# A change to a kernel

A Trainium2 kernel in raw Bass. Each change is traced through the code before it is run; then its result is given, and at the end why.

## The inputs

From the reference program:

~~~python
kernel_name = 'mk_decoder_postln_d2_seqx_r4_1d9c9b'
~~~

The reference program's inputs, by name, type and shape:

~~~text
x: float32 [4, 512, 256]
ctx_1024: float32 [4, 512, 256]
L0_attn_W_in: float32 [256, 256]
L0_attn_b_in: float32 [256]
L0_attn_W_lam: float32 [256, 256]
L0_attn_b_lam: float32 [256]
L0_attn_W_gate: float32 [256, 256]
L0_attn_b_gate: float32 [256]
L0_attn_W_out: float32 [256, 256]
L0_attn_b_out: float32 [256]
L0_attn_gamma: float32 [256]
L0_attn_beta: float32 [256]
L0_xattn_W_ih: float32 [1024, 512]
L0_xattn_W_hh: float32 [1024, 256]
L0_xattn_b_ih: float32 [1024]
L0_xattn_b_hh: float32 [1024]
L0_xattn_Wq: float32 [256, 256]
L0_xattn_Wout: float32 [256, 512]
L0_xattn_b_out: float32 [256]
L0_ffn_router_w: float32 [256, 8]
L0_ffn_router_b: float32 [8]
L0_ffn_we_gate: float32 [8, 256, 256]
L0_ffn_we_up: float32 [8, 256, 256]
L0_ffn_we_down: float32 [8, 256, 256]
L1_attn_x_r: float32 [256]
L1_attn_x_w: float32 [256]
L1_attn_x_k: float32 [256]
L1_attn_x_v: float32 [256]
L1_attn_x_a: float32 [256]
L1_attn_x_g: float32 [256]
L1_attn_k_k: float32 [256]
L1_attn_k_a: float32 [256]
L1_attn_r_k: float32 [16, 16]
L1_attn_W_r: float32 [256, 256]
L1_attn_W_k: float32 [256, 256]
L1_attn_W_v: float32 [256, 256]
L1_attn_W_o: float32 [256, 256]
L1_attn_w_lora_a: float32 [256, 64]
L1_attn_w_lora_b: float32 [64, 256]
L1_attn_w_lora_bias: float32 [256]
L1_attn_a_lora_a: float32 [256, 64]
L1_attn_a_lora_b: float32 [64, 256]
L1_attn_a_lora_bias: float32 [256]
L1_attn_g_lora_a: float32 [256, 128]
L1_attn_g_lora_b: float32 [128, 256]
L1_attn_g_lora_bias: float32 [256]
L1_attn_gn_weight: float32 [256]
L1_attn_gn_bias: float32 [256]
L1_xattn_Wq: float32 [256, 256]
L1_xattn_bq: float32 [256]
L1_xattn_Wk: float32 [256, 256]
L1_xattn_bk: float32 [256]
L1_xattn_Wv: float32 [256, 256]
L1_xattn_bv: float32 [256]
L1_ffn_gate_w: float32 [4, 256]
L1_ffn_eg: float32 [4, 688, 256]
L1_ffn_eu: float32 [4, 688, 256]
L1_ffn_ed: float32 [4, 256, 688]
L1_ffn_sg: float32 [688, 256]
L1_ffn_su: float32 [688, 256]
L1_ffn_sd: float32 [256, 688]
~~~

## The kernel

This version passes the check below. Parts that the changes do not touch are left out, as marked.

~~~python
import math
from contextlib import ExitStack
import numpy as np
import concourse.bass as bass
from concourse import mybir
F32 = mybir.dt.float32
F32R = mybir.dt.float32r
ALU = mybir.AluOpType
ACT = mybir.ActivationFunctionType
AX_X = mybir.AxisListType.X
AX_XY = mybir.AxisListType.XY
P = 128
BATCH, SEQ, DIM = 4, 512, 256
KC = DIM // P
TOK = BATCH * SEQ
NB = 512
BLOCKS = TOK // NB
QUARTERS = 4
STRIP = P // QUARTERS
SHIFT = BATCH
LN_EPS = 1e-5
class Scope:
    def __init__(self, nc):
        self.nc = nc
        self.stack = ExitStack()
        self.running = ExitStack()
        self.sems = []
# ... lines 28 to 42 left out
    def sb(self, name, shape, dtype=F32):
        return self.stack.enter_context(self.nc.sbuf_tensor(name, shape, dtype))
    def ps(self, name, shape):
        return self.stack.enter_context(self.nc.psum_tensor(name, shape, F32))
    def sem(self, name):
        self.sems.append(self.stack.enter_context(self.nc.semaphore(name)))
        return self.sems[-1]
    def block(self):
        return self.running.enter_context(self.nc.Block())
def over_chunks(ap, n=KC):
    return ap.unsqueeze(1).to_broadcast([ap.shape[0], n, ap.shape[1]])
class LayerNorm:
    def __init__(self, s, name, mean_ps, var_ps, width=NB):
# ... lines 56 to 59 left out
        self.y_ready = s.sem(f"{name}_y_ready")
# ... lines 61 to 66 left out
    def mean(self, pe, n, y, ones):
        pe.wait_ge(self.y_ready, n + 1)
        for k in range(KC):
            mm = pe.matmul(self.mean_ps, ones, y(k), start=(k == 0), stop=(k == KC - 1))
        mm.then_inc(self.mean_ready, 1)
    def deviation(self, dve, n, y):
        dve.wait_ge(self.mean_ready, n + 1)
        dve.tensor_tensor(self.d[:, :, :], y, over_chunks(self.mean_ps), ALU.subtract)\
           .then_inc(self.d_ready, 1)
    def squares(self, act, n):
        act.wait_ge(self.d_ready, n + 1)
        act.activation(self.sq[:, :, :], self.d[:, :, :], ACT.Square).then_inc(self.sq_ready, 1)
    def variance(self, pe, n, ones):
        pe.wait_ge(self.sq_ready, n + 1)
        for k in range(KC):
            mm = pe.matmul(self.var_ps, ones, self.sq[:, k, :], start=(k == 0), stop=(k == KC - 1))
        mm.then_inc(self.var_ready, 1)
    def root(self, act, n, eps):
        act.wait_ge(self.var_ready, n + 1)
        act.activation(self.rstd[:, :], self.var_ps, ACT.Sqrt, bias=eps).then_inc(self.std_ready, 1)
    def result(self, dve, n, out):
        dve.wait_ge(self.std_ready, n + 1)
        dve.reciprocal(self.rstd[:, :], self.rstd[:, :]).then_inc(self.rstd_ready, 1)
        dve.wait_ge(self.rstd_ready, n + 1)
        return dve.tensor_tensor(out, self.d[:, :, :], over_chunks(self.rstd[:, :]), ALU.mult)
# ... lines 92 to 98 left out
        gate = s.sb("rec_gate", [P, KC, NB])
# ... lines 100 to 105 left out
        gate_ps = s.ps("rec_gate_ps", [P, KC, NB])
# ... lines 107 to 111 left out
        loaded = s.sem("rec_loaded")
        proj_ready = {m: s.sem(f"rec_{m}_ready") for m in ("in", "gate", "lam")}
        kept = {m: s.sem(f"rec_{m}_kept") for m in ("in", "gate", "lam")}
# ... lines 115 to 120 left out
        LOADS = 10
# ... lines 122 to 139 left out
            def output(i):
                pe.wait_ge(hg_ready, i + 1)
                for o in range(KC):
                    for k in range(KC):
                        mm = pe.matmul(out_ps[:, o, :], w["out"][:, k, o * P:(o + 1) * P], hg[:, k, :],
                                       start=(k == 0), stop=(k == KC - 1))
                mm.then_inc(out_ready, 1)
# ... lines 147 to 247 left out
SRC = 512
# ... lines 249 to 251 left out
TILES = TOK // P
GATE_W = GATES * HID
HALF_W = 3 * STRIP
SPACE = 4
ROWS = SPACE * (BATCH - 1) + 1
PAD = SPACE
# ... lines 258 to 267 left out
def attention_lstm_phase(nc, d, g, next_weights):
    xg_dram = nc.dram_tensor("xg_rows", [XROWS, GATE_W], F32, kind="Internal").ap()
    with Scope(nc) as s:
# ... lines 271 to 275 left out
        ident = s.sb("lstm_ident", [P, P])
# ... lines 277 to 407 left out
        with Scope(nc) as q:
# ... lines 409 to 485 left out
            def _(sp):
                def load_x(t, u):
                    sp.dma_start(xg[0:BATCH, u, :], xg_dram[bass.ds(t * BATCH, BATCH), :]).then_inc(xg_loaded[u], 16)
# ... lines 489 to 495 stand in the diff
                        t = i * UNROLL + u
# ... lines 497 to 501 left out
            def _(pe):
# ... lines 503 to 722 left out
def norm_phase(nc, g, name, load=None, out=None):
    QT = NB // QUARTERS
    with Scope(nc) as s:
# ... lines 726 to 737 left out
        spread = s.sem(f"{name}_spread")
        x_done = s.sem(f"{name}_x_done")
# ... lines 740 to 784 left out
            def squares(i):
                act.wait_ge(d_ready, i + 1)
                act.activation(sq[:, i, :, :], d[:, i, :, :], ACT.Square).then_inc(sq_ready, 1)
# ... lines 788 to 794 left out
        def _(dve):
            def deviation(i):
                dve.wait_ge(mean_ready, i + 1)
                dve.tensor_tensor(d[:, i, :, :], x_cols(i), over_chunks(mean_ps[:, i, :]), ALU.subtract).then_inc(d_ready, 1)
            def result(i):
                dve.wait_ge(spread, i + 1)
                dve.tensor_tensor(x_cols(i), d[:, i, :, :], over_chunks(rstd_ps[:, i % 2, :]), ALU.mult).then_inc(x_done, 1)
# ... lines 802 to 809 left out
            result(BLOCKS - 1)
# ... lines 811 to 818 stand in the diff
        self.logits = s.sb(f"{name}_logits", [P, TB, E])
        self.expo = s.sb(f"{name}_expo", [P, TB, E])
        self.above = s.sb(f"{name}_above", [P, TB, E, E])
        self.same = s.sb(f"{name}_same", [P, TB, E, E])
        self.before = s.sb(f"{name}_before", [P, E, E])
# ... lines 824 to 830 stand in the diff
        self.logits_turned = s.sem(f"{name}_logits_turned")
# ... lines 832 to 836 left out
        self.weight_rows_ready = s.sem(f"{name}_weight_rows_ready")
        self.STEPS = 14 if softmax_first else 10
    def gpsimd(self, pool):
        pool.memset(self.before[:, :, :], 0.0).then_inc(self.filled, 1)
        pool.wait_ge(self.filled, 1)
        for e in range(1, self.n):
            ins = pool.memset(self.before[:, e, 0:e], 1.0)
        ins.then_inc(self.filled, 1)
    def sum_logits(self, pe, n, w, x):
        for k in range(KC):
            mm = pe.matmul(self.rows_ps, w[:, k, :], x(k), start=(k == 0), stop=(k == KC - 1))
        mm.then_inc(self.logit_rows_summed, 1)
    def turn_logits(self, pe, n, ident):
        pe.wait_ge(self.logit_rows_ready, n + 1)
        for c in range(TB):
            mm = pe.matmul(self.cols_ps[:, c, :], self.logit_rows[:, c * P:(c + 1) * P],
                           ident[0:self.n, 0:self.n], start=True, stop=True)
        mm.then_inc(self.logits_turned, 1)
    def turn_weights(self, pe, n, ident):
        pe.wait_ge(self.weights_ready, n + 1)
        for c in range(TB):
            mm = pe.matmul(self.rows_ps[:, c * P:(c + 1) * P], self.weights[:, c, :], ident, start=True, stop=True)
        mm.then_inc(self.weights_turned, 1)
# ... lines 860 to 870 stand in the diff
            at[0] += 1
            ins.then_inc(self.step, 1)
            dve.wait_ge(self.step, n * self.STEPS + at[0])
        def spread(ap):
            return ap.unsqueeze(2).to_broadcast([P, TB, E])
# ... lines 876 to 906 left out
    def __init__(self, name, routed, shared, inner, softmax_first):
        self.name, self.routed, self.softmax_first, self.inner = name, routed, softmax_first, inner
        self.order = [routed] * shared + list(range(routed))
        self.chunks = -(-inner // P)
        self.rows = -(-inner // self.chunks)
        self.last_rows = inner - (self.chunks - 1) * self.rows
    def rows_of(self, c):
        return self.rows if c < self.chunks - 1 else self.last_rows
class RawWeights:
    LOADS = 4
    def __init__(self, s, d, x):
        self.d, self.x = d, x
        self.gu = s.sb(f"{x.name}_raw_gu", [P, 2, 2, KC * x.inner])
        self.down = s.sb(f"{x.name}_raw_down", [P, 2, x.chunks * DIM])
        self.loaded = [s.sem(f"{x.name}_raw_loaded{n}") for n in range(2)]
    def load(self, sp, ei):
# ... lines 923 to 927 left out
        down = self.d[f"{x.name}_w_down"][e]
        kept = self.down[:, buf, :].rearrange("p (c n) -> p c n", c=x.chunks)
# ... lines 930 to 935 stand in the diff
    NP = 2 * IC
    HI, LO = range(2)
    with Scope(nc) as s:
        w_router = s.sb(f"{x.name}_w_router", [P, KC, E])
        b_router = s.sb(f"{x.name}_b_router", [E, 1])
        pick = s.sb(f"{x.name}_pick", [E, E, P])
        ident = s.sb(f"{x.name}_ident", [P, P])
        loaded = s.sem(f"{x.name}_loaded")
        LOADS = 4 if f"{x.name}_b_router" in d else 3
        def load(sp):
            sp.dma_start(w_router[:, :, :], d[f"{x.name}_w_router"]).then_inc(loaded, 16)
            sp.dma_start(pick[:, :, :], d["pick"][0:E, 0:E, :]).then_inc(loaded, 16)
            sp.dma_start(ident[:, :], d["ident"]).then_inc(loaded, 16)
            if LOADS == 4:
                sp.dma_start(b_router[:, :], d[f"{x.name}_b_router"]).then_inc(loaded, 16)
# ... lines 951 to 954 left out
        gu = s.sb(f"{x.name}_gu", [P, 2, NB])
        gu_in = s.sb(f"{x.name}_gu_in", [P, 2, 2, NB], F32R)
        spread = s.sb(f"{x.name}_spread", [P, NB])
        part = s.sb(f"{x.name}_part", [P, KC, NB])
        gate_ps = s.ps(f"{x.name}_gate_ps", [P, 2, NB])
        up_ps = s.ps(f"{x.name}_up_ps", [P, 2, NB])
        down_ps = s.ps(f"{x.name}_down_ps", [P, KC, NB])
        aux_ps = s.ps(f"{x.name}_aux_ps", [P, 2, NB])
# ... lines 963 to 968 left out
        gate_ready = s.sem(f"{x.name}_gate_ready")
        up_ready = s.sem(f"{x.name}_up_ready")
        silu_ready = s.sem(f"{x.name}_silu_ready")
        gu_ready = s.sem(f"{x.name}_gu_ready")
# ... lines 973 to 975 left out
        spread_ready = s.sem(f"{x.name}_spread_ready")
        down_ready = s.sem(f"{x.name}_down_ready")
        down_used = s.sem(f"{x.name}_down_used")
        x_done = s.sem(f"{x.name}_x_done")
        router = Router(s, f"{x.name}_router", E, x.softmax_first, aux_ps[0:E, 0, :],
                        aux_ps[:, 1, 0:TB * E].rearrange("p (c e) -> p c e", e=E))
# ... lines 982 to 986 left out
        def weighted(ei):
            return x.order[ei] < E
# ... lines 989 to 1198 left out
HEADS, HD = 16, 16
HALF = HD // 2
LORA = 64
LORA_G = 128
STEPS = P // BATCH
UNIT_KEY, DECAY, RECV, B_IN, KEY, VALUE = range(6)
VK_STEPS = 16
SA, OUT = range(2)
# ... lines 1207 to 1212 stand in the diff
    return ap.unsqueeze(2).to_broadcast([P, HEADS, HD])
# ... lines 1214 to 1221 stand in the diff
        wa_g = s.sb("rw_wa_g", [P, KC, LORA_G])
        wb = {m: s.sb(f"rw_wb_{m}", [n, DIM]) for m, n in (("w", LORA), ("a", LORA), ("g", LORA_G))}
        w_o = s.sb("rw_w_o", [P, KC, DIM])
        rows = s.sb("rw_rows", [P, 8, DIM])
        W_BIAS, A_BIAS, G_BIAS, K_K, K_A, R_K, GN_W, GN_B = range(8)
# ... lines 1227 to 1234 stand in the diff
            for m in "wa":
                sp.dma_start(wa[m][:, OWN, :, :], d[f"rw_wa_{m}"]).then_inc(loaded, 16)
            sp.dma_start(wa_g[:, :, :], d["rw_wa_g"]).then_inc(loaded, 16)
            for m in "wag":
                sp.dma_start(wb[m][:, :], d[f"rw_wb_{m}"]).then_inc(loaded, 16)
            sp.dma_start(w_o[:, :, :], d["rw_w_o"]).then_inc(loaded, 16)
# ... lines 1241 to 1247 stand in the diff
        lora_w = s.sb("rw_lora_w", [LORA, P])
        lora_a = s.sb("rw_lora_a", [LORA, P])
        lora_g = s.sb("rw_lora_g", [P, P])
        sig = s.sb("rw_sig", [P, 2, DIM])
        k = s.sb("rw_k", [P, DIM])
        kk = s.sb("rw_kk", [P, DIM])
# ... lines 1254 to 1259 left out
        gate = s.sb("rw_gate", [P, 2, DIM])
        bonus = s.sb("rw_bonus", [P, 2, DIM])
        sc = s.sb("rw_sc", [P, 2, SCAN_IN - 1, STEPS + 1, HD])
        sc_value = s.sb("rw_sc_value", [P, 2, STEPS, HALF])
        vk = s.sb("rw_vk", [P, VK_STEPS, HALF, HD])
        state = s.sb("rw_state", [P, 2, HALF, HD])
        terms = s.sb("rw_terms", [P, 3, HALF, HD])
        sums = s.sb("rw_sums", [P, 2, 2, HALF, STEPS])
        sab = s.sb("rw_sab", [P, HALF, HD])
        kept = s.sb("rw_kept", [P, HALF, HD])
        o = s.sb("rw_o", [P, DIM])
        mean = s.sb("rw_mean", [P, HEADS])
        dev = s.sb("rw_dev", [P, DIM])
        dev_sq = s.sb("rw_dev_sq", [P, DIM])
# ... lines 1274 to 1288 stand in the diff
        rkv_ready = s.sem("rw_rkv_ready")
# ... lines 1290 to 1293 left out
        g_ready = s.sem("rw_g_ready")
        zeroed = s.sem("rw_zeroed")
        sig_ready = s.sem("rw_sig_ready")
        decay_ready = s.sem("rw_decay_ready")
        rv_ready = s.sem("rw_rv_ready")
        kk_ready = s.sem("rw_kk_ready")
# ... lines 1300 to 1310 left out
        bonus_ready = s.sem("rw_bonus_ready")
        kv_turned = s.sem("rw_kv_turned")
        q_turned = s.sem("rw_q_turned")
        gate_ready = s.sem("rw_gate_ready")
        vk_ready = s.sem("rw_vk_ready")
        terms_ready = s.sem("rw_terms_ready")
        sums_ready = s.sem("rw_sums_ready")
        recv_carried = s.sem("rw_recv_carried")
        sab_ready = s.sem("rw_sab_ready")
        state_ready = s.sem("rw_state_ready")
# ... lines 1321 to 1329 left out
        affine = s.sem("rw_affine")
        gated_ready = s.sem("rw_gated_ready")
        gated_turned = s.sem("rw_gated_turned")
        o_col_ready = s.sem("rw_o_col_ready")
# ... lines 1334 to 1345 stand in the diff
        def by_batch(ap):
            return ap.rearrange("p k (b t) -> p k b t", b=BATCH)
        @block.tensor
        def _(pe):
            def sums(out, lhs, rhs):
                for part in (OWN, LAST):
                    for k in range(KC):
                        mm = pe.matmul(out, lhs(part, k), rhs(part, k), start=(part == OWN and k == 0),
                                       stop=(part == LAST and k == KC - 1))
# ... lines 1355 to 1409 stand in the diff
                act.activation(lora_w[:, :], col_ps[0:LORA, 2, :], ACT.Tanh).then_inc(inner_ready, 1)
                act.wait_ge(rkv_ready, m + 1)
                act.copy(q[:, RECV, :], rv_ps[:, 0, :])
                act.copy(q[:, VALUE, :], rv_ps[:, 1, :]).then_inc(rv_ready, 1)
# ... lines 1414 to 1419 stand in the diff
                act.activation(sig[:, :, :], wa_ps[:, :, :], ACT.Sigmoid).then_inc(sig_ready, 1)
                act.wait_ge(sig_ready, m + 1)
                act.mul(q[:, DECAY, :], sig[:, 0, :], math.exp(-0.5)).then_inc(decay_ready, 1)
            def project_norm(m):
                act.wait_ge(kk_floored, m + 1)
# ... lines 1425 to 1434 stand in the diff
                act.wait_ge(var_ready, c + 1)
                act.activation(var[:, :], var[:, :], ACT.Sqrt, scale=1.0 / HD, bias=g.eps[:, :]).then_inc(std_ready, 1)
# ... lines 1437 to 1461 stand in the diff
        def _(pool):
            def output_dev(c):
                pool.wait_ge(mean_ready, c + 1)
                pool.tensor_tensor(heads(dev[:, :]), heads(o[:, :]), per_head(mean[:, :]), ALU.subtract).then_inc(dev_ready, 1)
            def output_gate(c, parity):
                pool.wait_ge(std_inverse, c + 1)
                pool.tensor_tensor(heads(dev[:, :]), heads(dev[:, :]), per_head(var[:, :]), ALU.mult).then_inc(normed, 1)
                pool.wait_ge(normed, c + 1)
                steps = ((dev, dev, rows[:, GN_W, :], ALU.mult), (dev, dev, rows[:, GN_B, :], ALU.add),
                         (dev, dev, bonus[:, parity, :], ALU.add), (gated, dev, gate[:, parity, :], ALU.mult))
                for n, (out, a, b, op) in enumerate(steps):
                    ins = pool.tensor_tensor(out[:, :], a[:, :], b, op)
                    if n < len(steps) - 1:
                        ins.then_inc(affine, 1)
# ... lines 1476 to 1490 left out
            def project_unit_key(m):
                pool.wait_ge(kk_inverse, m + 1)
                pool.tensor_tensor(heads(q[:, UNIT_KEY, :]), heads(kk[:, :]), per_head(kk_norm[:, :]), ALU.mult).then_inc(unit_key_ready, 1)
                pool.wait_ge(unit_key_ready, m + 1)
                pool.tensor_tensor(q[:, B_IN, :], q[:, UNIT_KEY, :], sig[:, 1, :], ALU.mult).then_inc(b_in_ready, 1)
            def project_bonus(m, parity):
# ... lines 1497 to 1513 stand in the diff
            pool.wait_ge(w_mixed, 1)
# ... lines 1515 to 1521 stand in the diff
        def _(dve):
            def turn_blocks(parity, n):
                rows_of = q[:, n, :].rearrange("p (h j) -> p j h", j=HD).unsqueeze(2).to_broadcast([P, HD, 2, HEADS])
                late = 1 if n == RECV else 0
# ... lines 1526 to 1560 left out
            def output(t, c, parity):
# ... lines 1562 to 1568 left out
                elif t == 14:
                    dve.wait_ge(dev_sq_ready, c + 1)
                    dve.tensor_reduce(var[:, :], heads(dev_sq[:, :]), AX_X, ALU.add).then_inc(var_ready, 1)
# ... lines 1572 to 1574 left out
                elif t == 31:
# ... lines 1576 to 1607 stand in the diff
                dve.tensor_tensor(vk[:, :, :, :],
                                  sc_value[:, parity, steps, :].unsqueeze(3)
                                  .to_broadcast([P, VK_STEPS, HALF, HD]),
                                  each_row(sc[:, parity, KEY, steps, :]), ALU.mult).then_inc(vk_ready, 1)
            def last_sums():
                dve.wait_ge(state_ready, TILES * STEPS + 1)
                dve.tensor_tensor(terms[:, RECV, :, :], state[:, 0, :, :], each_row(sc[:, 1, RECV, STEPS, :]), ALU.mult)\
                   .then_inc(terms_ready, 1)
# ... lines 1616 to 1640 stand in the diff
QC = SEQ // P
SCALE = float(DIM) ** -0.5
def cross_attention_phase(nc, d, g, next_weights):
    with Scope(nc) as s:
        w = {m: s.sb(f"ca_w_{m}", [P, KC, DIM]) for m in ("q", "k", "v")}
        b = {m: s.sb(f"ca_b_{m}", [P, KC]) for m in ("q", "k", "v")}
        ident = s.sb("ca_ident", [P, P])
# ... lines 1648 to 1651 left out
        k_ = s.sb("ca_k", [P, KC, SRC])
# ... lines 1653 to 1657 left out
        loaded = s.sem("ca_loaded")
        LOADS = 8
        def load(sp):
            sp.dma_start(ctx_all[:, :, :], d["ctxT"]).then_inc(loaded, 16)
            for m in ("q", "k", "v"):
                sp.dma_start(w[m][:, :, :], d[f"ca_w_{m}"]).then_inc(loaded, 16)
                sp.dma_start(b[m][:, :], d[f"ca_b_{m}"]).then_inc(loaded, 16)
            sp.dma_start(ident[:, :], d["ident"]).then_inc(loaded, 16)
# ... lines 1666 to 1806 left out
MIXTURE0 = Experts("mix", routed=8, shared=0, inner=256, softmax_first=False)
# ... lines 1808 to 1810 left out
def decoder_program(nc, d):
    with Scope(nc) as s:
        g = Shared()
        g.xT = s.sb("xT", [P, KC, SHIFT + TOK])
        g.mean_mat = s.sb("mean_mat", [P, P])
        g.spread = s.sb("spread", [P, QUARTERS, P])
# ... lines 1817 to 1829 stand in the diff
            mixture_phase(nc, d, g, MIXTURE1, raw)
# ... lines 1831 to 1898 left out
    pick = np.zeros((most, most, P), np.float32)
    pick[np.arange(most), np.arange(most)] = 1
# ... lines 1901 to 1915 left out
~~~

## The check

Each version is built for the chip and then run in the instruction-level simulator with its race detector on. The run must end, and the outputs must be finite and agree with the reference within bounds. A version can fail by a data race, a semaphore race, a deadlock, NaN or inf, wrong values, a read of memory that it has not written, or a refusal by the build. The simulator fills memory that was never written with NaN and refuses most reads of bytes that still belong to an earlier tile.

## Change 1, to the kernel above

~~~diff
--- before.py
+++ after.py
@@ -489,7 +489,7 @@
                 sp.wait_ge(xg_zeroed, 1)
                 for u in range(UNROLL):
                     load_x(u, u)
-                for ei in range(2):
+                for ei in range(len(next_weights.x.order)):
                     next_weights.load(sp, ei)
                 with sp.Fori(0, SEQ // UNROLL) as i:
                     for u in range(UNROLL):
@@ -811,8 +811,9 @@
 TOP = 2
 TB = NB // P
 class Router:
-    def __init__(self, s, name, experts, softmax_first, rows_ps, cols_ps):
+    def __init__(self, s, name, experts, softmax_first, rows_ps, cols_ps, kept_blocks=BLOCKS):
         E = self.n = experts
+        self.kept_blocks = kept_blocks
         self.softmax_first = softmax_first
         self.rows_ps, self.cols_ps = rows_ps, cols_ps
         self.logit_rows = s.sb(f"{name}_logit_rows", [E, NB])
@@ -824,7 +825,7 @@
         self.rank = s.sb(f"{name}_rank", [P, TB, E])
         self.total = s.sb(f"{name}_total", [P, TB])
         self.weights = s.sb(f"{name}_weights", [P, TB, E])
-        self.weight_rows = s.sb(f"{name}_weight_rows", [E, TOK])
+        self.weight_rows = s.sb(f"{name}_weight_rows", [E, kept_blocks * NB])
         self.filled = s.sem(f"{name}_filled")
         self.logit_rows_summed = s.sem(f"{name}_logit_rows_summed")
         self.logit_rows_ready = s.sem(f"{name}_logit_rows_ready")
@@ -860,11 +861,16 @@
     def keep_logits(self, act, n, bias):
         act.wait_ge(self.logit_rows_summed, n + 1)
         act.activation(self.logit_rows[:, :], self.rows_ps, ACT.Identity, bias=bias).then_inc(self.logit_rows_ready, 1)
-    def keep_weights(self, act, n):
+    def keep_expo(self, act, n):
         act.wait_ge(self.shifted, n + 1)
         act.activation(self.expo[:, :, :], self.expo[:, :, :], ACT.Exp).then_inc(self.expo_ready, 1)
+    def keep_rows(self, act, n):
+        at = bass.ds(n * NB, NB) if self.kept_blocks == BLOCKS else slice(0, NB)
         act.wait_ge(self.weights_turned, n + 1)
-        act.copy(self.weight_rows[:, bass.ds(n * NB, NB)], self.rows_ps).then_inc(self.weight_rows_ready, 1)
+        act.copy(self.weight_rows[:, at], self.rows_ps).then_inc(self.weight_rows_ready, 1)
+    def keep_weights(self, act, n):
+        self.keep_expo(act, n)
+        self.keep_rows(act, n)
     def vector(self, dve, n):
         E, at = self.n, [0]
         def then(ins):
@@ -930,6 +936,23 @@
         sp.dma_start(kept[0:x.rows, 0:x.chunks - 1, :], down[0:full, :].rearrange("(c p) n -> p c n", p=x.rows))\
           .then_inc(self.loaded[buf], 16)
         sp.dma_start(kept[0:x.last_rows, x.chunks - 1, :], down[full:x.inner, :]).then_inc(self.loaded[buf], 16)
+class ResidentWeights:
+    LOADS = 3
+    def __init__(self, s, d, x):
+        assert x.last_rows == x.rows == P
+        self.d, self.x = d, x
+        self.gu = s.sb(f"{x.name}_gu", [P, len(x.order), 2, KC * x.inner])
+        self.down = s.sb(f"{x.name}_down", [P, len(x.order), x.chunks, DIM])
+        self.loaded = s.sem(f"{x.name}_weights_loaded")
+    def load(self, sp, ei):
+        x, e = self.x, self.x.order[ei]
+        for m, name in enumerate(("gate", "up")):
+            sp.dma_start(self.gu[:, ei, m, :].rearrange("p (k n) -> p k n", k=KC), self.d[f"{x.name}_w_{name}"][e])\
+              .then_inc(self.loaded, 16)
+        sp.dma_start(self.down[:, ei, :, :], self.d[f"{x.name}_w_down"][e].rearrange("(c p) n -> p c n", p=P))\
+          .then_inc(self.loaded, 16)
+    def all_loaded(self):
+        return 16 * self.LOADS * len(self.x.order)
 def mixture_phase(nc, d, g, x, raw):
     E, IC, INNER = x.routed, x.chunks, x.inner
     PAIRS = BLOCKS // 2
@@ -1207,6 +1230,7 @@
 SCAN_IN = 6
 MIXES = "rwkva"
 OWN, LAST = range(2)
+SLOTS = 4
 def heads(ap):
     return ap.rearrange("p (h j) -> p h j", j=HD)
 def per_head(ap):
@@ -1214,8 +1238,14 @@
 def each_row(ap):
     shape = list(ap.shape)
     return ap.unsqueeze(len(shape) - 1).to_broadcast([*shape[:-1], HALF, HD])
-def rwkv_phase(nc, d, g):
+def mixture_rwkv_phase(nc, d, g, x_, weights):
+    E, IC, INNER = x_.routed, x_.chunks, x_.inner
+    CHUNKS = IC * len(x_.order)
+    assert x_.order == list(range(E))
     with Scope(nc) as s:
+        w_router = s.sb("mix_w_router", [P, KC, E])
+        b_router = s.sb("mix_b_router", [E, 1])
+        pick = s.sb("mix_pick", [E, E, P])
         mix_w = s.sb("rw_mix_w", [P, len(MIXES), KC])
         w = {m: s.sb(f"rw_w_{m}", [P, 2, KC, DIM]) for m in ("r", "k", "v", "kk")}
         wa = {m: s.sb(f"rw_wa_{m}", [P, 2, KC, LORA]) for m in "wa"}
@@ -1227,8 +1257,11 @@
         less_k_a = s.sb("rw_less_k_a", [P, DIM])
         ident = s.sb("rw_ident", [P, P])
         loaded = s.sem("rw_loaded")
-        LOADS = 1 + 3 + 3 + 3 + 1 + 8 + 1
+        LOADS = 1 + 3 + 3 + 3 + 1 + 8 + 1 + 3
         def load(sp):
+            sp.dma_start(w_router[:, :, :], d["mix_w_router"]).then_inc(loaded, 16)
+            sp.dma_start(b_router[:, :], d["mix_b_router"]).then_inc(loaded, 16)
+            sp.dma_start(pick[:, :, :], d["pick"][0:E, 0:E, :]).then_inc(loaded, 16)
             sp.dma_start(mix_w[:, :, :], d["rw_mix_w"]).then_inc(loaded, 16)
             for m in "rkv":
                 sp.dma_start(w[m][:, OWN, :, :], d[f"rw_w_{m}"]).then_inc(loaded, 16)
@@ -1241,7 +1274,7 @@
             for n, m in enumerate(("w_bias", "a_bias", "g_bias", "k_k", "k_a", "r_k", "gn_w", "gn_b")):
                 sp.dma_start(rows[:, n, :], d[f"rw_{m}"].partition_broadcast(P)).then_inc(loaded, 16)
             sp.dma_start(ident[:, :], d["ident"]).then_inc(loaded, 16)
-        norm_phase(nc, g, "ln_mixture0", load)
+        norm_phase(nc, g, "mix_ln", load)
         first = s.sb("rw_first", [P, P])
         x_in = s.sb("rw_x_in", [P, 2, KC, P])
         r_col = s.sb("rw_r_col", [P, KC, P])
@@ -1274,15 +1307,35 @@
         var = s.sb("rw_var", [P, HEADS])
         gated = s.sb("rw_gated", [P, DIM])
         o_col = s.sb("rw_o_col", [P, KC, P])
-        rv_ps = s.ps("rw_rv_ps", [P, 2, DIM])
-        k_ps = s.ps("rw_k_ps", [P, 2, DIM])
-        wa_ps = s.ps("rw_wa_ps", [P, 2, DIM])
-        g_ps = s.ps("rw_g_ps", [P, NB])
-        col_ps = s.ps("rw_col_ps", [P, 4, P])
-        lg_ps = s.ps("rw_lg_ps", [P, NB])
-        o_col_ps = s.ps("rw_o_col_ps", [P, KC, P])
-        y_ps = s.ps("rw_y_ps", [P, KC, P])
+        gu = s.sb("mix_gated", [P, 2, NB])
+        gw = s.sb("mix_weighted", [P, 2, NB])
+        gate_ps = s.ps("mix_gate_ps", [P, NB])
+        up_ps = s.ps("mix_up_ps", [P, NB])
+        down_ps = s.ps("mix_down_ps", [P, KC, NB])
+        aux_ps = s.ps("mix_aux_ps", [P, NB])
+        bank_a = s.ps("rw_bank_a", [P, NB])
+        bank_b = s.ps("rw_bank_b", [P, 2, DIM])
+        bank_c = s.ps("rw_bank_c", [P, 2, DIM])
+        col_ps = bank_a[:, :].rearrange("p (a n) -> p a n", a=4)
+        o_col_ps = bank_a[:, 0:KC * P].rearrange("p (a n) -> p a n", a=KC)
+        y_ps = bank_a[:, KC * P:].rearrange("p (a n) -> p a n", a=KC)
+        lg_ps = bank_a
+        k_ps = wa_ps = bank_b
+        rv_ps = bank_c
+        g_ps = bank_c[:, 0, :]
+        router = Router(s, "mix_router", E, x_.softmax_first, aux_ps[0:E, :],
+                        aux_ps[:, 0:TB * E].rearrange("p (c e) -> p c e", e=E), kept_blocks=1)
+        ln = LayerNorm(s, "mix_out_ln", gate_ps[:, :], up_ps[:, :])
+        mix_gate_ready = s.sem("mix_gate_ready")
+        mix_up_ready = s.sem("mix_up_ready")
+        silu_ready = s.sem("mix_silu_ready")
+        gu_ready = s.sem("mix_gu_ready")
+        spread_ready = s.sem("mix_spread_ready")
+        gw_ready = s.sem("mix_gw_ready")
+        down_ready = s.sem("mix_down_ready")
+        ln_done = s.sem("mix_ln_done")
         w_step = s.sem("rw_w_step")
+        w_own = s.sem("rw_w_own")
         w_mixed = s.sem("rw_w_mixed")
         x_copied = s.sem("rw_x_copied")
         cols_ready = s.sem("rw_cols_ready")
@@ -1334,12 +1387,13 @@
         y_ready = s.sem("rw_y_ready")
         x_done = s.sem("rw_x_done")
         block = s.block()
-        def tiles(engine, tile):
-            tile(0, 0, True, False)
-            with engine.Fori(0, TILES // 2 - 1) as i:
-                for u in (1, 2):
-                    tile(2 * i + u, u % 2, True, True)
-            tile(TILES - 1, 1, False, True)
+        def token_block(i):
+            return g.xT[:, :, SHIFT + i * NB:SHIFT + (i + 1) * NB]
+        def side_by_side(scan_slot, mixture):
+            for c in range(TILES):
+                for t in range(STEPS):
+                    scan_slot(c, t, c + 1 < TILES, c > 0)
+                    next(mixture, None)
         def tokens(c, before=0):
             cols = g.xT[:, :, bass.ds(SHIFT * (1 - before) + c * P, P)]
             return cols.rearrange("p k (t b) -> p k b t", b=BATCH)
@@ -1355,55 +1409,134 @@
                 return mm
             def x(part, k):
                 return x_in[:, part, k, :]
-            def project(m):
+            def project_columns(m):
                 pe.wait_ge(x_copied, m + 1)
+                if m >= 3:
+                    pe.wait_ge(x_done, m - 2)
                 for o_ in range(KC):
                     sums(col_ps[:, o_, :], lambda part, k: w["r"][:, part, k, o_ * P:(o_ + 1) * P], x)
                 sums(col_ps[0:LORA, 2, :], lambda part, k: wa["w"][:, part, k, :], x)
                 sums(col_ps[0:LORA, 3, :], lambda part, k: wa["a"][:, part, k, :], x).then_inc(cols_ready, 1)
+                if m >= 1:
+                    pe.wait_ge(sig_ready, m)
+                    pe.wait_ge(gate_ready, m)
                 for ps, name in ((k_ps[:, 0, :], "k"), (k_ps[:, 1, :], "kk"), (rv_ps[:, 0, :], "r"), (rv_ps[:, 1, :], "v")):
                     mm = sums(ps, x, lambda part, k: w[name][:, part, k, :])
                 mm.then_inc(rkv_ready, 1)
+            def project_inner(m):
                 pe.wait_ge(inner_ready, m + 1)
                 for k in range(KC):
                     mm = pe.matmul(lg_ps[:, 0:P], wa_g[:, k, :], r_col[:, k, :], start=(k == 0), stop=(k == KC - 1))
                 mm.then_inc(lg_ready, 1)
+                pe.wait_ge(kk_ready, m + 1)
                 for n, (inner, m_) in enumerate(((lora_w, "w"), (lora_a, "a"))):
                     pe.matmul(wa_ps[:, n, :], first[:, :], rows[:, (W_BIAS, A_BIAS)[n], :], start=True, stop=False)
                     mm = pe.matmul(wa_ps[:, n, :], inner[:, :], wb[m_][:, :], start=False, stop=True)
                 mm.then_inc(outer_ready, 1)
+            def project_gate(m):
                 pe.wait_ge(lg_act, m + 1)
-                pe.matmul(g_ps[:, 0:DIM], first[:, :], rows[:, G_BIAS, :], start=True, stop=False)
-                pe.matmul(g_ps[:, 0:DIM], lora_g[:, :], wb["g"][:, :], start=False, stop=True).then_inc(g_ready, 1)
-            def output(c):
+                pe.wait_ge(rv_ready, m + 1)
+                pe.matmul(g_ps, first[:, :], rows[:, G_BIAS, :], start=True, stop=False)
+                pe.matmul(g_ps, lora_g[:, :], wb["g"][:, :], start=False, stop=True).then_inc(g_ready, 1)
+            def output_turn(c):
                 pe.wait_ge(gated_ready, c + 1)
                 for k in range(KC):
                     mm = pe.transpose(o_col_ps[:, k, :], gated[:, k * P:(k + 1) * P], ident[:, :])
                 mm.then_inc(gated_turned, 1)
+            def output(c):
                 pe.wait_ge(o_col_ready, c + 1)
                 for o_ in range(KC):
                     for k in range(KC):
                         mm = pe.matmul(y_ps[:, o_, :], w_o[:, k, o_ * P:(o_ + 1) * P], o_col[:, k, :],
                                        start=(k == 0), stop=(k == KC - 1))
                 mm.then_inc(y_ready, 1)
-            def tile(c, parity, has_next, has_last):
-                if has_next:
-                    pe.wait_ge(gate_ready, c + 1)
-                    project(c + 1)
-                if has_last:
+            def scan_slot(c, t, has_next, has_last):
+                if has_next and t == 0:
+                    project_columns(c + 1)
+                if has_next and t == 3:
+                    project_inner(c + 1)
+                if has_next and t == 5:
+                    project_gate(c + 1)
+                if has_last and t == 22:
+                    output_turn(c - 1)
+                if has_last and t == 25:
                     output(c - 1)
+            def mixture(blocks, slots):
+                def gate_up(i, n):
+                    gn = i * CHUNKS + n
+                    e, c = n // IC, n % IC
+                    if gn > 0:
+                        pe.wait_ge(silu_ready, gn)
+                    for k in range(KC):
+                        lo = k * INNER + c * P
+                        mm = pe.matmul(gate_ps[:, :], weights.gu[:, e, 0, lo:lo + P], token_block(i)[:, k, :],
+                                       start=(k == 0), stop=(k == KC - 1))
+                    mm.then_inc(mix_gate_ready, 1)
+                    if gn > 0:
+                        pe.wait_ge(gu_ready, gn)
+                    for k in range(KC):
+                        lo = k * INNER + c * P
+                        mm = pe.matmul(up_ps[:, :], weights.gu[:, e, 1, lo:lo + P], token_block(i)[:, k, :],
+                                       start=(k == 0), stop=(k == KC - 1))
+                    mm.then_inc(mix_up_ready, 1)
+                def spread(i, n):
+                    gn = i * CHUNKS + n
+                    if gn > 0:
+                        pe.wait_ge(gw_ready, gn)
+                    pe.matmul(aux_ps[:, :], pick[:, n // IC, :], router.weight_rows[:, :], start=True, stop=True)\
+                      .then_inc(spread_ready, 1)
+                def down(i, n):
+                    pe.wait_ge(gw_ready, i * CHUNKS + n + 1)
+                    for o_ in range(KC):
+                        mm = pe.matmul(down_ps[:, o_, :], weights.down[:, n // IC, n % IC, o_ * P:(o_ + 1) * P], gw[:, n % 2, :],
+                                       start=(n == 0), stop=(n == CHUNKS - 1))
+                    mm.then_inc(down_ready, 1)
+                for i in blocks:
+                    if i > 0:
+                        pe.wait_ge(ln_done, i)
+                        pe.wait_ge(gw_ready, i * CHUNKS)
+                    router.sum_logits(pe, i, w_router, lambda k: token_block(i)[:, k, :])
+                    gate_up(i, 0)
+                    yield from (None for _ in range(slots))
+                    router.turn_logits(pe, i, ident[:, :])
+                    yield from (None for _ in range(slots))
+                    router.turn_weights(pe, i, ident[:, :])
+                    pe.wait_ge(router.weight_rows_ready, i + 1)
+                    spread(i, 0)
+                    for n in range(1, CHUNKS):
+                        gate_up(i, n)
+                        if n % IC == 0:
+                            spread(i, n)
+                        down(i, n - 1)
+                        yield from (None for _ in range(slots))
+                    down(i, CHUNKS - 1)
+                    yield from (None for _ in range(slots))
+                    ln.mean(pe, i, lambda k: token_block(i)[:, k, :], g.mean_mat[:, :])
+                    yield from (None for _ in range(slots))
+                    ln.variance(pe, i, g.mean_mat[:, :])
+                    yield from (None for _ in range(slots))
             pe.wait_ge(loaded, 16 * LOADS)
+            pe.wait_ge(weights.loaded, weights.all_loaded())
+            for _ in mixture(range(0, 1), 1):
+                pass
             pe.wait_ge(zeroed, 2)
             pe.wait_ge(w_mixed, 1)
-            project(0)
-            tiles(pe, tile)
+            project_columns(0)
+            project_inner(0)
+            project_gate(0)
+            side_by_side(scan_slot, mixture(range(1, BLOCKS), SLOTS))
+            output_turn(TILES - 1)
             output(TILES - 1)
         @block.scalar
         def _(act):
             def copy_x(m):
+                act.wait_ge(ln_done, m // TB + 1)
                 act.copy(by_batch(x_in[:, LAST, :, :]), tokens(m, before=1))
                 act.copy(by_batch(x_in[:, OWN, :, :]), tokens(m)).then_inc(x_copied, 1)
             def project_products(m):
+                if m > 0:
+                    act.wait_ge(q_turned, m)
+                    act.wait_ge(bonus_ready, m)
                 act.wait_ge(cols_ready, m + 1)
                 act.copy(r_col[:, :, :], col_ps[:, 0:KC, :])
                 act.copy(lora_a[:, :], col_ps[0:LORA, 3, :])
@@ -1414,6 +1547,7 @@
                 act.activation(kk_sq[:, :], k_ps[:, 1, :], ACT.Square).then_inc(kk_sq_ready, 1)
                 act.copy(k[:, :], k_ps[:, 0, :])
                 act.copy(kk[:, :], k_ps[:, 1, :]).then_inc(kk_ready, 1)
+            def project_inner(m):
                 act.wait_ge(lg_ready, m + 1)
                 act.activation(lora_g[:, :], lg_ps[:, 0:P], ACT.Sigmoid).then_inc(lg_act, 1)
                 act.wait_ge(outer_ready, m + 1)
@@ -1425,10 +1559,11 @@
                 act.activation(kk_norm[:, :], kk_norm[:, :], ACT.Sqrt).then_inc(kk_norm_ready, 1)
             def project_gate(m, parity):
                 act.wait_ge(g_ready, m + 1)
-                act.copy(gate[:, parity, :], g_ps[:, 0:DIM]).then_inc(gate_ready, 1)
-            def output_square(c):
+                act.copy(gate[:, parity, :], g_ps).then_inc(gate_ready, 1)
+            def output_mean(c):
                 act.wait_ge(o_sum_ready, c + 1)
                 act.mul(mean[:, :], mean[:, :], 1.0 / HD).then_inc(mean_ready, 1)
+            def output_dev_square(c):
                 act.wait_ge(dev_ready, c + 1)
                 act.activation(dev_sq[:, :], dev[:, :], ACT.Square).then_inc(dev_sq_ready, 1)
             def output_std(c):
@@ -1437,25 +1572,58 @@
             def output_columns(c):
                 act.wait_ge(gated_turned, c + 1)
                 act.copy(o_col[:, :, :], o_col_ps[:, :, :]).then_inc(o_col_ready, 1)
-            def tile(c, parity, has_next, has_last):
-                if has_next:
+            def scan_slot(c, t, has_next, has_last):
+                if has_next and t == 0:
                     copy_x(c + 1)
-                    act.wait_ge(q_turned, c + 1)
-                    act.wait_ge(bonus_ready, c + 1)
+                if has_next and t == 1:
                     project_products(c + 1)
+                if has_next and t == 4:
+                    project_inner(c + 1)
+                if has_next and t == 8:
                     project_norm(c + 1)
-                if has_last:
-                    output_square(c - 1)
+                if has_last and t == 10:
+                    output_mean(c - 1)
+                if has_last and t == 12:
+                    output_dev_square(c - 1)
+                if has_last and t == 15:
                     output_std(c - 1)
+                if has_next and t == 20:
+                    project_gate(c + 1, (c + 1) % 2)
+                if has_last and t == 24:
                     output_columns(c - 1)
-                if has_next:
-                    project_gate(c + 1, 1 - parity)
+            def mixture(blocks, slots):
+                def silu(i, n):
+                    gn = i * CHUNKS + n
+                    act.wait_ge(mix_gate_ready, gn + 1)
+                    if gn >= 2:
+                        act.wait_ge(gw_ready, gn - 1)
+                    act.activation(gu[:, n % 2, :], gate_ps[:, :], ACT.Silu).then_inc(silu_ready, 1)
+                for i in blocks:
+                    router.keep_logits(act, i, b_router[:, :])
+                    silu(i, 0)
+                    yield from (None for _ in range(slots))
+                    router.keep_expo(act, i)
+                    yield from (None for _ in range(slots))
+                    router.keep_rows(act, i)
+                    for n in range(1, CHUNKS):
+                        silu(i, n)
+                        yield from (None for _ in range(slots))
+                    yield from (None for _ in range(slots))
+                    ln.squares(act, i)
+                    yield from (None for _ in range(slots))
+                    ln.root(act, i, g.eps[:, :])
+                    yield from (None for _ in range(slots))
+            act.wait_ge(loaded, 16 * LOADS)
+            for _ in mixture(range(0, 1), 1):
+                pass
             copy_x(0)
             project_products(0)
+            project_inner(0)
             project_norm(0)
             project_gate(0, 0)
-            tiles(act, tile)
-            output_square(TILES - 1)
+            side_by_side(scan_slot, mixture(range(1, BLOCKS), SLOTS))
+            output_mean(TILES - 1)
+            output_dev_square(TILES - 1)
             output_std(TILES - 1)
             output_columns(TILES - 1)
         @block.gpsimd
@@ -1497,17 +1665,18 @@
                 pool.wait_ge(rk_summed, m + 1)
                 pool.tensor_tensor(heads(bonus[:, parity, :]), heads(q[:, VALUE, :]), per_head(rk_sum[:, :]), ALU.mult)\
                     .then_inc(bonus_ready, 1)
-            def tile(c, parity, has_next, has_last):
-                if has_next:
+            def scan_slot(c, t, has_next, has_last):
+                if has_next and t == 5:
                     project_key(c + 1)
-                if has_last:
+                if has_last and t == 10:
                     output_dev(c - 1)
-                if has_next:
+                if has_next and t == 11:
                     project_unit_key(c + 1)
-                if has_last:
-                    output_gate(c - 1, 1 - parity)
-                if has_next:
-                    project_bonus(c + 1, 1 - parity)
+                if has_next and t == 14:
+                    project_bonus(c + 1, (c + 1) % 2)
+                if has_last and t == 18:
+                    output_gate(c - 1, (c - 1) % 2)
+            router.gpsimd(pool)
             pool.memset(first[:, :], 0.0).then_inc(zeroed, 1)
             pool.wait_ge(zeroed, 1)
             pool.memset(first[0:1, :], 1.0).then_inc(zeroed, 1)
@@ -1515,7 +1684,7 @@
             project_key(0)
             project_unit_key(0)
             project_bonus(0, 0)
-            tiles(pool, tile)
+            side_by_side(scan_slot, iter(()))
             output_dev(TILES - 1)
             output_gate(TILES - 1, 1)
         @block.vector
@@ -1576,32 +1745,74 @@
                     dve.wait_ge(y_ready, c + 1)
                     x = tokens(c)
                     dve.tensor_tensor(x, x, by_batch(y_ps[:, :, :]), ALU.add).then_inc(x_done, 1)
-            def tile(c, parity, has_next, has_last):
-                dve.wait_ge(q_turned, c + 1)
-                dve.wait_ge(recv_carried, c + 1)
-                for t in range(STEPS):
-                    n = c * STEPS + t
-                    if has_next:
-                        project(t, c + 1, 1 - parity)
-                    if t % VK_STEPS == 0:
-                        values_keys(c, parity, t)
-                    before, after = state[:, t % 2, :, :], state[:, 1 - t % 2, :, :]
-                    dve.wait_ge(state_ready, n + 1)
-                    dve.tensor_tensor(terms[:, :, :, :], before.unsqueeze(1).to_broadcast([P, 3, HALF, HD]),
-                                      sc[:, parity, UNIT_KEY:RECV + 1, t, :].unsqueeze(2).to_broadcast([P, 3, HALF, HD]),
-                                      ALU.mult).then_inc(terms_ready, 1)
-                    at = sums[:, parity, :, :, t - 1] if t > 0 else sums[:, 1 - parity, :, :, STEPS - 1]
-                    dve.wait_ge(terms_ready, n + 1)
-                    dve.tensor_reduce(at, terms[:, 0:RECV + 1:RECV, :, :], AX_X, ALU.add).then_inc(sums_ready, 1)
-                    dve.wait_ge(vk_ready, 2 * c + t // VK_STEPS + 1)
-                    dve.tensor_tensor(kept[:, :, :], terms[:, DECAY, :, :], vk[:, t % VK_STEPS, :, :], ALU.add)
-                    dve.wait_ge(sums_ready, n + 1)
-                    dve.tensor_tensor(sab[:, :, :], at[:, SA, :].unsqueeze(2).to_broadcast([P, HALF, HD]),
-                                      each_row(sc[:, parity, B_IN, t, :]), ALU.mult).then_inc(sab_ready, 1)
-                    if has_last:
-                        output(t, c - 1, 1 - parity)
-                    dve.wait_ge(sab_ready, n + 1)
-                    dve.tensor_tensor(after, kept[:, :, :], sab[:, :, :], ALU.subtract).then_inc(state_ready, 1)
+            def scan_slot(c, t, has_next, has_last):
+                parity = c % 2
+                if t == 0:
+                    dve.wait_ge(q_turned, c + 1)
+                    dve.wait_ge(recv_carried, c + 1)
+                n = c * STEPS + t
+                if has_next:
+                    project(t, c + 1, 1 - parity)
+                if t % VK_STEPS == 0:
+                    values_keys(c, parity, t)
+                before, after = state[:, t % 2, :, :], state[:, 1 - t % 2, :, :]
+                dve.wait_ge(state_ready, n + 1)
+                dve.tensor_tensor(terms[:, :, :, :], before.unsqueeze(1).to_broadcast([P, 3, HALF, HD]),
+                                  sc[:, parity, UNIT_KEY:RECV + 1, t, :].unsqueeze(2).to_broadcast([P, 3, HALF, HD]),
+                                  ALU.mult).then_inc(terms_ready, 1)
+                at = sums[:, parity, :, :, t - 1] if t > 0 else sums[:, 1 - parity, :, :, STEPS - 1]
+                dve.wait_ge(terms_ready, n + 1)
+                dve.tensor_reduce(at, terms[:, 0:RECV + 1:RECV, :, :], AX_X, ALU.add).then_inc(sums_ready, 1)
+                dve.wait_ge(vk_ready, 2 * c + t // VK_STEPS + 1)
+                dve.tensor_tensor(kept[:, :, :], terms[:, DECAY, :, :], vk[:, t % VK_STEPS, :, :], ALU.add)
+                dve.wait_ge(sums_ready, n + 1)
+                dve.tensor_tensor(sab[:, :, :], at[:, SA, :].unsqueeze(2).to_broadcast([P, HALF, HD]),
+                                  each_row(sc[:, parity, B_IN, t, :]), ALU.mult).then_inc(sab_ready, 1)
+                if has_last:
+                    output(t, c - 1, 1 - parity)
+                dve.wait_ge(sab_ready, n + 1)
+                dve.tensor_tensor(after, kept[:, :, :], sab[:, :, :], ALU.subtract).then_inc(state_ready, 1)
+            def mixture(blocks, slots):
+                early, late = slots - slots // 2, slots // 2
+                def gated(i, n):
+                    gn = i * CHUNKS + n
+                    dve.wait_ge(silu_ready, gn + 1)
+                    dve.wait_ge(mix_up_ready, gn + 1)
+                    dve.tensor_tensor(gu[:, n % 2, :], gu[:, n % 2, :], up_ps[:, :], ALU.mult).then_inc(gu_ready, 1)
+                def weighted(i, n):
+                    gn = i * CHUNKS + n
+                    dve.wait_ge(spread_ready, gn // IC + 1)
+                    dve.wait_ge(gu_ready, gn + 1)
+                    if gn >= 2:
+                        dve.wait_ge(down_ready, gn - 1)
+                    dve.tensor_tensor(gw[:, n % 2, :], gu[:, n % 2, :], aux_ps[:, :], ALU.mult).then_inc(gw_ready, 1)
+                for i in blocks:
+                    x = token_block(i)
+                    yield from (None for _ in range(early))
+                    gated(i, 0)
+                    yield from (None for _ in range(late))
+                    yield from (None for _ in range(early))
+                    router.vector(dve, i)
+                    yield from (None for _ in range(late))
+                    for n in range(1, CHUNKS):
+                        yield from (None for _ in range(early))
+                        if n == 1:
+                            weighted(i, 0)
+                        gated(i, n)
+                        if late > 1:
+                            yield
+                        weighted(i, n)
+                        yield from (None for _ in range(late - 1 if late > 1 else late))
+                    yield from (None for _ in range(early))
+                    dve.wait_ge(down_ready, (i + 1) * CHUNKS)
+                    dve.tensor_tensor(x, down_ps[:, :, :], x, ALU.add).then_inc(ln.y_ready, 1)
+                    yield from (None for _ in range(late))
+                    yield from (None for _ in range(early))
+                    ln.deviation(dve, i, x)
+                    yield from (None for _ in range(late))
+                    yield from (None for _ in range(early))
+                    ln.result(dve, i, x).then_inc(ln_done, 1)
+                    yield from (None for _ in range(late))
             def values_keys(c, parity, t):
                 steps = slice(t, t + VK_STEPS)
                 dve.wait_ge(kv_turned, c + 1)
@@ -1616,25 +1827,30 @@
                 dve.wait_ge(terms_ready, TILES * STEPS + 1)
                 dve.tensor_reduce(sums[:, 1, OUT, :, STEPS - 1], terms[:, RECV, :, :], AX_X, ALU.add).then_inc(sums_ready, 1)
             dve.wait_ge(loaded, 16 * LOADS)
+            dve.wait_ge(router.filled, 2)
+            beside = mixture(range(0, 1), 1)
+            dve.tensor_scalar(less_k_a[:, :], rows[:, K_A, :], -1.0, 1.0, ALU.mult, ALU.add).then_inc(w_step, 1)
+            for _ in range(3):
+                next(beside, None)
             for n, name in enumerate(MIXES):
                 of = w[name] if name in w else wa[name]
                 for k_ in range(KC):
-                    dve.tensor_scalar(of[:, LAST, k_, :], of[:, OWN, k_, :], mix_w[:, n, k_:k_ + 1], None, ALU.mult)
-            dve.tensor_scalar(less_k_a[:, :], rows[:, K_A, :], -1.0, 1.0, ALU.mult, ALU.add).then_inc(w_step, 1)
-            dve.wait_ge(w_step, 1)
-            for name in MIXES:
-                of = w[name] if name in w else wa[name]
-                ins = dve.tensor_tensor(of[:, OWN, :, :], of[:, OWN, :, :], of[:, LAST, :, :], ALU.subtract)
-            ins.then_inc(w_step, 1)
-            dve.wait_ge(w_step, 2)
-            ins = dve.tensor_tensor(w["kk"][:, :, :, :].rearrange("p a k n -> p (a k) n"), w["k"][:, :, :, :].rearrange("p a k n -> p (a k) n"),
-                                    over_chunks(rows[:, K_K, :], 2 * KC), ALU.mult)
-            ins.then_inc(w_mixed, 1)
+                    dve.tensor_scalar(of[:, LAST, k_, :], of[:, OWN, k_, :], mix_w[:, n, k_:k_ + 1], None, ALU.mult)\
+                       .then_inc(w_step, 1)
+                next(beside, None)
+                dve.wait_ge(w_step, 1 + KC * (n + 1))
+                dve.tensor_tensor(of[:, OWN, :, :], of[:, OWN, :, :], of[:, LAST, :, :], ALU.subtract).then_inc(w_own, 1)
+                next(beside, None)
+            dve.wait_ge(w_own, len(MIXES))
+            dve.tensor_tensor(w["kk"][:, :, :, :].rearrange("p a k n -> p (a k) n"), w["k"][:, :, :, :].rearrange("p a k n -> p (a k) n"),
+                              over_chunks(rows[:, K_K, :], 2 * KC), ALU.mult).then_inc(w_mixed, 1)
+            for _ in beside:
+                pass
             dve.memset(sc[:, :, RECV, :, :], 0.0)
             dve.memset(state[:, 0, :, :], 0.0).then_inc(state_ready, 1)
             for t in range(STEPS):
                 project(t, 0, 0)
-            tiles(dve, tile)
+            side_by_side(scan_slot, mixture(range(1, BLOCKS), SLOTS))
             last_sums()
             for t in range(STEPS):
                 output(t, TILES - 1, 1)
@@ -1817,13 +2033,12 @@
         g.eps = s.sb("eps", [P, 1])
         g.consts = s.sem("consts")
         with Scope(nc) as m:
-            raw = RawWeights(m, d, MIXTURE0)
+            weights = ResidentWeights(m, d, MIXTURE0)
             with Scope(nc) as c:
                 g.ctxT = c.sb("ctxT", [P, KC, BATCH * SRC])
                 recurrence_phase(nc, d, g)
-                attention_lstm_phase(nc, d, g, raw)
-            mixture_phase(nc, d, g, MIXTURE0, raw)
-        rwkv_phase(nc, d, g)
+                attention_lstm_phase(nc, d, g, weights)
+            mixture_rwkv_phase(nc, d, g, MIXTURE0, weights)
         with Scope(nc) as m:
             raw = RawWeights(m, d, MIXTURE1)
             cross_attention_phase(nc, d, g, raw)
~~~

### Trace

1. The diff in order.
   - LSTM `sp`: prefetches all 8 experts instead of 2.
   - `Router`: adds `kept_blocks`; `weight_rows` becomes `[E, kept_blocks*NB]`; `keep_weights` splits into `keep_expo` and `keep_rows`.
   - `ResidentWeights`: new `mix_gu`, `mix_down`, and one semaphore.
   - `mixture_rwkv_phase`: adds router loads (LOADS +3) and the norm "mix_ln". PSUM is regrouped into gate, up, down (2 banks), aux, `bank_a`, `bank_b` and `bank_c`. New `mix_gated`, `mix_weighted`, `Router` and `LayerNorm`.
   - PE, ACT, Pool, DVE: `tile` becomes `scan_slot(c, t, ...)`, interleaved with a `mixture` generator.
   - DVE weight mixing: reordered onto `w_step` and `w_own`.
   - Top level: the two phases merge.

2. Resident loads. Each expert has 3 DMAs, so 8*3*16 = 384, and `all_loaded()` returns 16*3*8 = 384. PE waits on the full total, so no partial count is used. Sizes per partition are 8*2*512*4 = 32768 B and 8*2*256*4 = 16384 B, against 12 KiB before. The LSTM phase's buffers are mostly left out, so no total can be formed there.

3. PSUM space. One bank each for gate, up and aux, two for down, three for the shared ones: 8 of 8. The norm phase closes its own scope before these are allocated.

4. Does the aux bank collide inside the mixture? The order is `sum_logits`, ACT `keep_logits`, `turn_logits` (waits `logit_rows_ready`), DVE `vector`, `turn_weights` (waits `weights_ready`), ACT `keep_rows`, then `spread` behind `weight_rows_ready`. A later spread waits `gw_ready, gn`, so every earlier `weighted` has read aux. A new block waits `gw_ready, i * CHUNKS`, which is 16 for i = 1. Each handover has its wait.

5. Chunk counts, CHUNKS = 16, IC = 2. At n = 1: `gate_up` waits silu 1 and gu 1; `down(0)` waits gw 1; DVE runs `weighted(0)`, `gated(1)`, `weighted(1)`. At n = 2: `silu` waits gw 1 before rewriting `gu[0]`; `weighted(2)` waits down 1 before rewriting `gw[0]`, and `down(0)` was issued at n = 1. At n = 15: `spread_ready` needs 8, and the eighth spread was issued at n = 14. No cycle appears. For the next block, `ln_done` covers gate_ps, up_ps and down_ps after the layer norm's reads.

6. Do the generators keep step? Each yields 20 groups per block: PE 1+1+15+1+1+1, ACT the same, DVE 20. At 4 slots, block 1's `ln.result` comes near slot 78. `copy_x(4)` runs at c = 3, t = 0, slot 96, and waits `ln_done` 2. Block 3 finishes near slot 238, against need at slot 352. No deadlock here.

7. `bank_a`. `project_columns(c+1)` waits `x_done, m - 2` = c-1, the count after tile c-2's y was read. `lg_ps` is written after `inner_ready`; `output_turn` at t = 22 comes after PE's `lg_act` wait. For c = 15 no `project_columns` runs; `output_turn(14)` waits `gated_ready` 15, which descends from DVE work issued after the y read of tile 13. That order holds.

8. `bank_b` and `bank_c`. `wa_ps` waits `kk_ready`; the next `k_ps` waits `sig_ready, m`. `g_ps` waits `rv_ready`; the next `rv_ps` waits `gate_ready, m`. Closed on the producing counts.

9. DVE weight mixing. `less_k_a` gives `w_step` 1, each mix adds KC = 2, and the wait is `1 + KC*(n+1)`: 3 up to 11. `kk` waits `w_own` 5. The counts agree.

10. What orders the two-deep `gate` buffer now? The old ACT tile ran `output_columns(c - 1)` before `project_gate(c + 1, 1 - parity)`. The former waits `gated_turned`, so Pool had already read tile c-1's gate. The new slots put `if has_next and t == 20: project_gate(c + 1, (c + 1) % 2)` ahead of `t == 24: output_columns(c - 1)`.

11. Follow c = 1. ACT at t = 20 writes `gate[:, 0, :]` for tile 2, waiting only `g_ready` 3. Pool's `output_gate(0, 0)` at t = 18 reads `gate[:, 0, :]` in its last step. Could `g_ready` carry the order? PE's `project_gate(2)` at t = 5 waits `lg_act` and `rv_ready`, both from ACT; PE waits `gated_ready` 1 only at t = 22. Could ACT's earlier waits carry it? At t = 10, 12 and 15 it waits `o_sum_ready`, `dev_ready` and `var_ready`, all before Pool's `std_inverse` wait, and `output_std(0)` itself feeds that wait. The ACT waits of the mixture concern PE and DVE mixture work, none downstream of Pool's gated output.

12. Slot numbers match across engines but are only positions in separate queues. The Trainium skill's overview page says the engines run in parallel and synchronize only through semaphores. So after `output_std(0)`, ACT may write `gate[:, 0]` before or during Pool's read: Pool still has to pass `std_inverse`, `normed` and three `affine` steps. In the other direction, Pool's read has no wait on `gate_ready` 3 either. Neither order is enforced, so the accesses are unordered on every schedule.

13. `bonus` has the same depth. The old Pool order was `output_gate(c - 1, 1 - parity)` then `project_bonus(c + 1, 1 - parity)`. Now `project_bonus(c + 1, (c + 1) % 2)` is at t = 14 and `output_gate(c - 1, (c - 1) % 2)` at t = 18. At c = 1, tile 2's bonus overwrites `bonus[:, 0]`, and tile 0's gate then adds it. At a middle trip, c = 7, tile 8's replaces tile 6's. At c = 14, tile 15's replaces tile 13's. At c = 15 no bonus is written, so tile 14 is right. These are finite but wrong values, separate from the race.

14. Remaining places. `copy_x(c+1)` reads tile c's tail and tile c+1, while DVE's output in that slot writes tile c-1: disjoint columns. `x_in` is rewritten only after ACT has waited on the previous `rkv_ready`. `weight_rows` with one block is rewritten after `weights_turned`, issued on PE after the previous block's spreads. GpSimd gains no PSUM operand.

15. Ranking. Two faults follow from moving slots past the old order. The stale `bonus` is certain, but shows only when outputs are compared. The `gate` write by ACT against Pool's read has no semaphore path in either direction from c = 1, and a race detector meets it during the run. The forecast is a data race on `gate[:, 0, :]` at c = 1, with wrong values behind it.

Verdict before the run: it fails with a data race (chance of passing: 3 in 100).

### Result

The version failed with a data race.

~~~text
RaceCondition: Single-core race (core 0)
READ(rw_gate) without proper synchronization with prior op WRITE(rw_gate) which is Activation instruction #5783, but this READ is only synchronized with Activation instructions through #5781.
Prior Instruction I-3458 : ACT TensorCopy wait:S[rw_g_ready]>=3 out=[dt.float32@rw_gate_set:[[512, 128], [1, 256]]] in=[dt.float32@rw_bank_c_set:[[512, 128], [1, 256]]]  update:S[rw_gate_ready]++1
Current Instruction I-4118 :  PL TensorTensor wait:S[rw_affine]>=3 out=[dt.float32@rw_gated_set:[[256, 128], [1, 256]]] in=[dt.float32@rw_dev_set:[[256, 128], [1, 256]], dt.float32@rw_gate_set:[[512, 128], [1, 256]]] op=AluOpType.mult  update:S[rw_gated_ready]++1
~~~

## Trying a fix

Steps 10 to 12 found it: I-3458, awaiting `rw_g_ready` 3, is tile 2's gate write; I-4118, behind `rw_affine` 3, is tile 0's read. `output_columns` must precede `project_gate`. Step 13's `bonus` slip needs `output_gate` before `project_bonus`.

~~~diff
--- before.py
+++ after.py
@@ -1588,8 +1588,8 @@
                 if has_last and t == 15:
                     output_std(c - 1)
-                if has_next and t == 20:
-                    project_gate(c + 1, (c + 1) % 2)
                 if has_last and t == 24:
                     output_columns(c - 1)
+                if has_next and t == 24:
+                    project_gate(c + 1, (c + 1) % 2)
             def mixture(blocks, slots):
                 def silu(i, n):
@@ -1673,8 +1673,8 @@
                 if has_next and t == 11:
                     project_unit_key(c + 1)
-                if has_next and t == 14:
-                    project_bonus(c + 1, (c + 1) % 2)
                 if has_last and t == 18:
                     output_gate(c - 1, (c - 1) % 2)
+                if has_next and t == 18:
+                    project_bonus(c + 1, (c + 1) % 2)
             router.gpsimd(pool)
             pool.memset(first[:, :], 0.0).then_inc(zeroed, 1)
~~~

`gated_turned` now stands between Pool's gate read and the ACT overwrite, and Pool reads `bonus` before replacing it. No count or space changes. The risk is a cycle through DVE's left-out projection waits, but the old kernel ran the same Pool and ACT orders, and `output_std` stays at t = 15. A further race hidden by the first message is the larger doubt; passing is likely. Chance of passing: 82 in 100.

The patched version passed the check.

The run confirms that both reorderings together remove the reported race and give values within bounds; neither hunk was run alone, nor the patched version on a chip. The patch cures the fault and gives up only the early slots, 20 for the gate copy and 14 for `bonus`. "`output_columns` must precede `project_gate`" is too strong: an ACT wait on `gated_ready` for tile c - 1 before the copy would order it too.

## Why change 1 failed

The deciding rule: the write that refills a buffer slot has to be ordered after the last read of the old contents. If the reader is on another engine, the writer's queue has to wait on something that follows that read. In the old kernel ACT's `gated_turned` wait did this: it follows PE's transpose, which waits for Pool's `gated_ready`. For `bonus`, Pool's own order did it together with its `affine` wait behind the read: `output_gate` stood before `project_bonus`. A chip could therefore multiply tile 0 by tile 2's gate; that outcome was not run there.

The trace in hindsight. Steps 10 to 12 decided it and hold: the lost `gated_turned` path, `g_ready` 3 against tile 0's read, and no `gate_ready` 3 wait on Pool. Step 1 lists the norm "mix_ln" as added, but the diff only renames that call from "ln_mixture0". It also gives Pool a `mixture` generator, where the diff passes `iter(())`.

Recounted and holding: 384 for the loads, 8 banks, 20 groups per block, slots 78, 96, 238 and 352, and `w_step` 3 to 11.

Step 13's overwritten `bonus` is also real (step 15 calls it stale, but tile 0 gets tile 2's newer value): the failing order runs `project_bonus` at 14 before `output_gate` at 18. The patched version has both at 18, `output_gate` first. The wrong values were never seen in a run.

Step 7's tile 13 claim leans on left-out DVE output lines, and step 2's space total stayed open. The patched version, which keeps both, settles these for the simulator.

To carry over. When work of one tile is respread over slots on several engines, list for each reused buffer what formerly put the last read before the next write to the same slot (here tile c - 1's read before tile c + 1's write). Where it was a wait or an earlier instruction of the same engine, check that it, or another that orders the two, still precedes that write on the writer's own queue. Equal slot numbers on two engines order nothing.
